# A change to a kernel

A Trainium2 kernel in raw Bass. Each change is traced through the code before it is run; then its result is given, and at the end why.

## The inputs

From the reference program:

~~~python
kernel_name = 'mk_flamingo_gated_d2_seqx_r8_337f64'
~~~

The reference program's inputs, by name, type and shape:

~~~text
x: float32 [16, 64, 512]
ctx_4096: float32 [16, 64, 512]
mask_BxSxS2_ff0: float32 [16, 64, 64]
g_xattn: float32 [2]
g_ffn: float32 [2]
L0_xattn_Wq: float32 [64, 64]
L0_xattn_bq: float32 [64]
L0_xattn_Wk: float32 [64, 64]
L0_xattn_bk: float32 [64]
L0_xattn_Wv: float32 [64, 64]
L0_xattn_bv: float32 [64]
L0_ffn_weight: float32 [512, 512]
L0_ffn_bias: float32 [512]
L0_ffn_centroids: float32 [64, 512]
L0_ffn_assignments: int32 [512]
L1_xattn_wq: float32 [512, 4096]
L1_xattn_wk: float32 [512, 1024]
L1_xattn_wv: float32 [512, 1024]
L1_xattn_wo: float32 [4096, 512]
L1_ffn_w_gate: float32 [256, 512]
L1_ffn_s_wgate: float32 [256]
L1_ffn_w_up: float32 [256, 512]
L1_ffn_s_wup: float32 [256]
L1_ffn_w_down: float32 [512, 256]
L1_ffn_s_wdown: float32 [512]
L1_ffn_inv_gate: float32 [512]
L1_ffn_inv_up: float32 [512]
L1_ffn_inv_inter: float32 [256]
~~~

## The kernel

This version passes the check below. Parts that the changes do not touch are left out, as marked.

~~~python
from contextlib import ExitStack
import numpy as np
import concourse.bass as bass
from concourse import mybir
F32 = mybir.dt.float32
F32R = mybir.dt.float32r
BF16 = mybir.dt.bfloat16
I32 = mybir.dt.int32
ALU = mybir.AluOpType
ACT = mybir.ActivationFunctionType
AX = mybir.AxisListType
P = 128
B, S, D = 16, 64, 512
TOKENS = B * S
TILES = TOKENS // P
KC = D // P
LN_EPS = 1e-5
CLUSTERS = 64
W = CLUSTERS + D
# ... lines 20 to 27 left out
def row_sums(nc, dve, c, t, s_sum, s_mv, n):
    nc.vector.bn_stats(c["bn6"][:, t, :], c["x_sb"][:, t, :]).then_inc(s_sum, 1)
    dve.wait_ge(s_sum, n + 1)
    nc.vector.bn_aggr(c["mv"][:, t, :], c["bn6"][:, t, :]).then_inc(s_mv, 1)
def variance_eps(nc, c, s_var, a=0, b=TILES):
    nc.vector.tensor_scalar(c["veps"][:, a:b], c["mv"][:, a:b, 1], LN_EPS, None, ALU.add).then_inc(s_var, 1)
def inverse_deviation(nc, pool, c, s_var, s_rstd, a=0, b=TILES, n=1):
    pool.wait_ge(s_var, n)
    nc.gpsimd.tensor_tensor(c["rstd"][:, a:b, 0], c["veps"][:, a:b], c["mhalf"][:, a:b], ALU.pow)\
      .then_inc(s_rstd, 1)
def channel_attention(nc, d, c):
    x_sb, ident, tg = c["x_sb"], c["ident"], c["tg"]
# ... lines 40 to 45 left out
    with ExitStack() as ctx:
# ... lines 47 to 50 left out
        def sem(name):
            return ctx.enter_context(nc.semaphore(name))
        w_qk = sb("w_qk", [P, 2, P])
        w_qk_hi = sb("w_qk_hi", [P, 2, P], F32R)
        w_qk_lo = sb("w_qk_lo", [P, 2, P], F32R)
        w_v = sb("w_v", [P, P])
        b_qk = sb("b_qk", [P, 2])
        bv = sb("bv", [P, 2, S])
        xn = sb("xn0", [P, D])
        ctx_two = sb("ctx_two", [P, 2, D])
        ctx_stk = sb("ctx_stk", [P, 2, D], F32R)
        q_stk = sb("q_stk", [P, 2, D], F32R)
        k_hi = sb("k_hi", [P, 2, D], F32R)
        k_lo = sb("k_lo", [P, 2, D], F32R)
        v_sb = sb("v_sb", [P, KC, P])
        prob = sb("prob", [P, 4, D])
        nmax = sb("nmax0", [P, 8])
        zsum = sb("zsum0", [P, 8])
        rz = sb("rz0", [P, 8])
        p_t = sb("p_t", [P, 2, KC, D])
        QK = [bank("QK0"), bank("QK1")]
        RR = [bank("RR0"), bank("RR1"), bank("RR2")]
        TP = [c["PB2"][:, p, :] for p in range(2)]
        OB = c["ROW"]
        s_x = [sem(f"x{t}_loaded") for t in range(TILES)]
        s_wq, s_wv, s_par, s_ctx = sem("w_qk_loaded"), sem("w_v_loaded"), sem("params_loaded"), sem("ctx_loaded")
        s_zero = sem("weights_zeroed")
        s_tg = sem("gates_ready")
        s_sum, s_mv, s_var, s_rstd = sem("sums_ready"), sem("mean_var_ready"), sem("var_ready"), sem("rstd_ready")
        s_wqk, s_chi, s_clo = sem("w_qk_split"), sem("ctx_hi_ready"), sem("ctx_lo_ready")
        s_xn = sem("xn_ready")
        s_qk, qk_hi, qk_free = sem("qk_done"), sem("qk_hi_ready"), sem("qk_free")
        s_v, s_vsb = sem("v_done"), sem("v_ready")
        s_r = sem("r_done")
        s_max, s_exp, s_rz, s_p = sem("max_ready"), sem("exp_done"), sem("rz_ready"), sem("prob_ready")
        s_t, pt_act, pt_dve = sem("t_done"), sem("pt_by_act"), sem("pt_by_dve")
# ... lines 87 to 93 stand in the diff
        def _(sp):
            ctx_b = d["ctx"].rearrange("(t b p) n -> t p b n", b=2, p=S)
            def load_ctx(t):
                for h in range(2):
                    sp.dma_start(ctx_two[S * h:S * h + S, :, :], ctx_b[t, :, :, :]).then_inc(s_ctx, 16)
            load_ctx(0)
            sp.wait_ge(s_zero, 1)
            for b in range(2):
                rows = slice(S * b, S * b + S)
                sp.dma_start(w_v[rows, rows], d["WvT"]).then_inc(s_wv, 16)
            for t in range(TILES):
                sp.dma_start(x_sb[:, t, :], d["x"][P * t:P * t + P, :]).then_inc(s_x[t], 16)
            with sp.Fori(1, TILES) as t:
                sp.wait_ge(s_chi, 2 * t)
                sp.wait_ge(s_clo, 2 * t)
                load_ctx(t)
            sp.dma_start(c["bias0"][:, :], d["bias0"].partition_broadcast(P)).then_inc(c["s_small"], 16)
            sp.dma_start(c["assign_i"][:, :], d["assign"].partition_broadcast(CLUSTERS)).then_inc(c["s_small"], 16)
            sp.dma_start(c["cluster_id"][:, :], d["cluster_ids"]).then_inc(c["s_small"], 16)
            load_ahead(sp, d, c)
        def outside(t):
            return isinstance(t, int) and not 0 <= t < TILES
        def later(t):
            return not (isinstance(t, int) and t == 0)
        @block.scalar
        def _(act):
            act.dma_start(w_qk[:, :, :], d["WqkT"]).then_inc(s_wq, 16)
            act.dma_start(b_qk[:, :], d["b_qk"]).then_inc(s_wq, 16)
            act.dma_start(ident[:, :], d["ident"]).then_inc(s_par, 16)
            for b in range(2):
                act.dma_start(bv[:, b, :], d["bv"].partition_broadcast(P)).then_inc(s_par, 16)
            act.dma_start(tg[:, :], d["gates"].partition_broadcast(P)).then_inc(s_tg, 16)
            def ctx_round(t, b):
                if outside(t):
                    return
                act.wait_ge(s_ctx, 32 * t + 32)
                if later(t):
                    act.wait_ge(s_qk, 4 * t + 2 * b - 2)
                nc.scalar.activation(ctx_stk[:, b, :], ctx_two[:, b, :], ACT.Copy).then_inc(s_chi, 1)
            def qk_round(t, n):
                if outside(t):
                    return
                act.wait_ge(s_qk, 4 * t + n + 1)
                if later(t):
                    act.wait_ge(s_r, 8 * t - 4 + 4 * (n // 2))
                dst, is_k = (k_hi, 1) if n % 2 else (q_stk, 0)
                nc.scalar.activation(dst[:, n // 2, :], QK[n % 2][:, :], ACT.Identity,
                                     bias=b_qk[:, is_k:is_k + 1]).then_inc(qk_hi, 1)
            def exponentials(t, u):
                if outside(t):
                    return
                act.wait_ge(s_max, 8 * t + u + 1)
                if later(t) or u >= 4:
                    act.wait_ge(s_t, 8 * t + u - 3)
                nc.scalar.activation(prob[:, u % 4, :], RR[u % 3][:, :], ACT.Exp,
                                     bias=nmax[:, u:u + 1], accum_out=zsum[:, u:u + 1]).then_inc(s_exp, 1)
            def evacuate(t, u):
                if outside(t):
                    return
                act.wait_ge(s_t, 8 * t + u + 1)
# ... lines 154 to 160 stand in the diff
                    return
                act.wait_ge(s_raw, 16)
                nc.scalar.activation(ctx_hi[:, t, :], ctx_raw[:, t, :], ACT.Copy).then_inc(s_thi, 1)
            def weight_round(t):
                if isinstance(t, int) and not 1 <= t < TILES - 1:
                    return
                act.wait_ge(s_w, 16)
                nc.scalar.activation(w_hi[:, t - 1, :], w_raw[:, t - 1, :], ACT.Copy).then_inc(s_whi, 1)
            def step(i):
                qk_round(i, 3)
                ctx_round(i + 1, 1)
                exponentials(i, 1)
                qk_round(i + 1, 0)
                exponentials(i, 2)
                exponentials(i, 3)
                eighth_round(i)
                weight_round(i)
                exponentials(i, 4)
                evacuate(i, 0)
                exponentials(i, 5)
                qk_round(i + 1, 1)
                evacuate(i, 2)
                exponentials(i, 6)
                exponentials(i, 7)
                evacuate(i, 4)
                qk_round(i + 1, 2)
                ctx_round(i + 2, 0)
                exponentials(i + 1, 0)
                evacuate(i, 6)
            ctx_round(0, 0)
            act.wait_ge(s_wq, 32)
            nc.scalar.activation(w_qk_hi[:, :, :], w_qk[:, :, :], ACT.Copy).then_inc(s_wqk, 1)
            ctx_round(0, 1)
            qk_round(0, 0)
            qk_round(0, 1)
            act.dma_start(c["ctx_raw"][:, :, :], d["ctxT"].rearrange("(k p) n -> p k n", p=P)).then_inc(s_raw, 16)
            act.dma_start(c["w_raw"][:, :, :], d["w_cl"].rearrange("(k p) n -> p k n", p=P)).then_inc(s_w, 16)
            act.wait_ge(s_tg, 16)
            nc.scalar.activation(tg[:, :], tg[:, :], ACT.Tanh).then_inc(s_tg, 1)
            qk_round(0, 2)
            exponentials(0, 0)
            ctx_round(1, 0)
            qk_round(0, 3)
            exponentials(0, 1)
            ctx_round(1, 1)
            exponentials(0, 2)
            exponentials(0, 3)
            qk_round(1, 0)
            eighth_round(0)
            exponentials(0, 4)
            evacuate(0, 0)
            exponentials(0, 5)
            qk_round(1, 1)
            evacuate(0, 2)
            exponentials(0, 6)
            exponentials(0, 7)
            evacuate(0, 4)
            qk_round(1, 2)
            ctx_round(2, 0)
            exponentials(1, 0)
            evacuate(0, 6)
            with act.Fori(1, 6) as i:
# ... lines 223 to 228 stand in the diff
            nc.vector.memset(c["mhalf"][:, :], -0.5).then_inc(s_zero, 1)
# ... lines 230 to 237 stand in the diff
                                        ALU.subtract, ALU.mult).then_inc(s_xn, 1)
            def qk_rest(t, n):
                if outside(t):
                    return
                dve.wait_ge(qk_hi, 4 * t + n + 1)
                b, is_k = n // 2, n % 2
                if is_k:
                    nc.vector.scalar_tensor_tensor(out=k_lo[:, b, :], in0=QK[1][:, :],
                                                   scalar=b_qk[:, 1:2], in1=k_hi[:, b, :],
                                                   op0=ALU.add, op1=ALU.subtract).then_inc(qk_free, 1)
                else:
                    nc.vector.scalar_tensor_tensor(out=q_stk[S:P, b, :], in0=QK[0][S:P, :],
                                                   scalar=b_qk[S:P, 0:1], in1=q_stk[S:P, b, :],
                                                   op0=ALU.add, op1=ALU.subtract).then_inc(qk_free, 1)
            def value(t):
                if outside(t):
                    return
                dve.wait_ge(s_v, t + 1)
                if later(t):
                    dve.wait_ge(s_o, t)
                nc.vector.tensor_tensor(v_sb[:, :, :], OB[:, :].rearrange("p (j c) -> p j c", j=KC),
                                        bv[:, :, :].rearrange("p b c -> p (b c)").unsqueeze(1)
                                        .broadcast_to([P, KC, P]), ALU.add).then_inc(s_vsb, 1)
            def maximum(t, u):
                if outside(t):
                    return
                dve.wait_ge(s_r, 8 * t + u + 1)
                nc.vector.tensor_reduce(nmax[:, u:u + 1], RR[u % 3][:, :], AX.X, ALU.max,
                                        negate=True).then_inc(s_max, 1)
            def inverse(t, u):
                if outside(t):
                    return
                dve.wait_ge(s_exp, 8 * t + u + 1)
                nc.vector.reciprocal(rz[:, u:u + 1], zsum[:, u:u + 1]).then_inc(s_rz, 1)
            def evacuate(t, u):
                if outside(t):
                    return
                dve.wait_ge(s_t, 8 * t + u + 1)
                if later(t):
                    dve.wait_ge(s_o, t)
                nc.vector.tensor_copy(p_t[:, u // 4, :, (u % 4) * P:(u % 4 + 1) * P],
                                      TP[1][:, :].rearrange("p (j t) -> p j t", j=KC))\
                  .then_inc(pt_dve, 1)
            def update(t):
                if outside(t) or isinstance(t, int) and t == TILES - 1:
                    return
                dve.wait_ge(s_o, t + 1)
                nc.vector.scalar_tensor_tensor(out=x_sb[:, t, :], in0=OB[:, :], scalar=tg[:, 0:1],
                                               in1=x_sb[:, t, :], op0=ALU.mult, op1=ALU.add)\
                  .then_inc(s_upd, 1)
            def new_rows(t):
# ... lines 289 to 295 stand in the diff
            def step(i):
                inverse(i, 2)
                inverse(i, 3)
                update(i - 1)
                maximum(i, 4)
                new_rows(i - 1)
                maximum(i, 5)
                evacuate(i, 1)
                inverse(i, 4)
                maximum(i, 6)
                inverse(i, 5)
                maximum(i, 7)
                qk_rest(i + 1, 1)
                evacuate(i, 3)
                inverse(i, 6)
                normalize(i + 1)
                value(i)
                inverse(i, 7)
                evacuate(i, 5)
                maximum(i + 1, 0)
                qk_rest(i + 1, 2)
                evacuate(i, 7)
                maximum(i + 1, 1)
                inverse(i + 1, 0)
                maximum(i + 1, 2)
                qk_rest(i + 1, 3)
                maximum(i + 1, 3)
                inverse(i + 1, 1)
                qk_rest(i + 2, 0)
            dve.wait_ge(s_wqk, 1)
            nc.vector.tensor_tensor(w_qk_lo[:, :, :], w_qk[:, :, :], w_qk_hi[:, :, :], ALU.subtract)\
              .then_inc(s_wqk, 1)
            dve.wait_ge(s_wq, 32)
            for t in range(2):
                old_rows(t)
            dve.wait_ge(s_mv, 2)
            variance_eps(nc, c, s_var, 0, 2)
            qk_rest(0, 0)
# ... lines 334 to 357 stand in the diff
            inverse(0, 4)
            maximum(0, 6)
            inverse(0, 5)
            maximum(0, 7)
            qk_rest(1, 1)
            evacuate(0, 3)
            inverse(0, 6)
            normalize(1)
            dve.wait_ge(s_par, 48)
            value(0)
            inverse(0, 7)
            evacuate(0, 5)
            maximum(1, 0)
            qk_rest(1, 2)
            evacuate(0, 7)
            maximum(1, 1)
            inverse(1, 0)
            maximum(1, 2)
            qk_rest(1, 3)
            maximum(1, 3)
            inverse(1, 1)
            qk_rest(2, 0)
            inverse(1, 2)
            inverse(1, 3)
# ... lines 382 to 394 stand in the diff
            normalize(2)
            value(1)
            inverse(1, 7)
            evacuate(1, 5)
            maximum(2, 0)
            qk_rest(2, 2)
            evacuate(1, 7)
            maximum(2, 1)
            inverse(2, 0)
            maximum(2, 2)
            qk_rest(2, 3)
# ... lines 406 to 412 stand in the diff
            inverse(7, 2)
            inverse(7, 3)
            update(6)
            maximum(7, 4)
            maximum(7, 5)
            evacuate(7, 1)
            inverse(7, 4)
            maximum(7, 6)
            inverse(7, 5)
# ... lines 422 to 437 stand in the diff
                nc.vector.tensor_scalar(c["ctx_raw"][:, t, 0:D], x_sb[:, t, :], mv[:, t, 0:1], rstd[:, t, :],
                                        ALU.subtract, ALU.mult).then_inc(s_lxn, 1)
        @block.gpsimd
        def _(pool):
            def ctx_rest(t, b):
                if outside(t):
                    return
                pool.wait_ge(s_chi, 2 * t + b + 1)
                nc.gpsimd.tensor_tensor(ctx_stk[S:P, b, :], ctx_two[S:P, b, :], ctx_stk[S:P, b, :],
# ... lines 447 to 453 stand in the diff
                    return
                pool.wait_ge(s_thi, t + 1)
                nc.gpsimd.tensor_tensor(ctx_lo[:, t, :], ctx_raw[:, t, :], ctx_hi[:, t, :],
                                        ALU.subtract).then_inc(s_tlo, 1)
            def weight_rest(t):
                if isinstance(t, int) and not 1 <= t < TILES - 1:
                    return
                pool.wait_ge(s_whi, t)
# ... lines 462 to 468 stand in the diff
                                        rz[:, u:u + 1].broadcast_to([P, D]), ALU.mult).then_inc(s_p, 1)
            def step(i):
                probabilities(i - 1, 4)
                weight_rest(i - 1)
                probabilities(i - 1, 5)
                probabilities(i - 1, 6)
                probabilities(i - 1, 7)
                waited((i - 1), s_p, 8 * (i - 1) + 8)
                ctx_rest(i + 1, 0)
                eighth_rest(i - 1)
                probabilities(i, 0)
                waited(i, s_p, 8 * i + 1)
                ctx_rest(i + 1, 1)
                probabilities(i, 1)
                probabilities(i, 2)
                probabilities(i, 3)
            ctx_rest(0, 0)
            ctx_rest(0, 1)
            pool.wait_ge(s_zero, 2)
            inverse_deviation(nc, pool, c, s_var, s_rstd, 0, 2)
            pool.wait_ge(s_rstd, 1)
            probabilities(0, 0)
            pool.wait_ge(s_p, 8 * 0 + 1)
            ctx_rest(1, 0)
            ctx_rest(1, 1)
# ... lines 494 to 500 stand in the diff
            probabilities(0, 7)
            pool.wait_ge(s_p, 8 * 0 + 8)
            ctx_rest(2, 0)
            eighth_rest(0)
            probabilities(1, 0)
            pool.wait_ge(s_p, 8 * 1 + 1)
            ctx_rest(2, 1)
# ... lines 508 to 514 stand in the diff
            inverse_deviation(nc, pool, c, s_var2, s_rstd2, 0, TILES - 1)
        @block.tensor
        def _(pe):
            def project(t, n):
                if outside(t):
                    return
                b, w = n // 2, n % 2
                pe.wait_ge(s_clo, 2 * t + b + 1)
                if later(t) or n >= 2:
                    pe.wait_ge(qk_free, 4 * t + n - 1)
                nc.tensor.matmul(QK[w][:, :], w_qk_lo[:, w, :], ctx_stk[:, b, :], start=True, stop=False)
                nc.tensor.matmul(QK[w][:, :], w_qk_hi[:, w, :], ctx_stk[:, b, :],
                                 start=False, stop=True).then_inc(s_qk, 1)
            def values(t):
                if outside(t):
                    return
                pe.wait_ge(s_xn, t + 1)
                if later(t):
                    pe.wait_ge(s_upd, t)
                else:
                    pe.wait_ge(s_wv, 32)
                for j in range(KC):
                    mm = nc.tensor.matmul(OB[:, j * P:(j + 1) * P], xn[:, j * P:(j + 1) * P], w_v[:, :],
                                          start=True, stop=True)
                mm.then_inc(s_v, 1)
            def scores(t, u):
                if outside(t):
                    return
                b, i = u // 4, u % 4
                if i == 0:
                    pe.wait_ge(qk_free, 4 * t + 2 * b + 2)
                if u >= 3:
                    pe.wait_ge(s_exp, 8 * t + u - 2)
                elif u < 2 and later(t):
                    pe.wait_ge(s_exp, 8 * t + u - 1)
                q = q_stk[:, b, i * P:(i + 1) * P]
                nc.tensor.matmul(RR[u % 3][:, :], q, k_hi[:, b, :], start=True, stop=False)
                nc.tensor.matmul(RR[u % 3][:, :], q, k_lo[:, b, :], start=False, stop=True).then_inc(s_r, 1)
# ... lines 553 to 559 stand in the diff
                    pe.wait_ge(s_par, 48)
                for j in range(KC):
                    mm = nc.tensor.transpose(TP[u % 2][:, j * P:(j + 1) * P],
                                             prob[:, u % 4, j * P:(j + 1) * P], ident[:, :])
                mm.then_inc(s_t, 1)
# ... lines 565 to 572 stand in the diff
                        rows = slice(S * b, S * b + S)
                        mm = nc.tensor.matmul(OB[rows, :], v_sb[:, j, rows], p_t[:, b, j, :],
                                              start=(j == 0), stop=(j == KC - 1))
                mm.then_inc(s_o, 1)
            def step(i):
                transposes(i - 1, 1)
                project(i, 1)
                scores(i - 1, 6)
                scores(i - 1, 7)
                project(i, 2)
                transposes(i - 1, 2)
                transposes(i - 1, 3)
                values(i - 1)
                transposes(i - 1, 4)
                transposes(i - 1, 5)
                scores(i, 0)
                scores(i, 1)
                scores(i, 2)
                transposes(i - 1, 6)
                transposes(i - 1, 7)
                project(i, 3)
                scores(i, 3)
                project(i + 1, 0)
                outputs(i - 1)
                scores(i, 4)
                scores(i, 5)
                transposes(i, 0)
            pe.wait_ge(s_wqk, 2)
            project(0, 0)
            project(0, 1)
            project(0, 2)
            scores(0, 0)
# ... lines 605 to 612 left out
            with pe.Fori(1, 7) as i:
                step(i)
            for i in range(7, 9):
                step(i)
# ... lines 617 to 624 left out
def clustered_linear(nc, d, c):
    x_sb, ident, tg = c["x_sb"], c["ident"], c["tg"]
# ... lines 627 to 632 left out
    with ExitStack() as ctx:
# ... lines 634 to 637 left out
        def sem(name):
            return ctx.enter_context(nc.semaphore(name))
        xn = c["ctx_raw"][:, :, 0:D]
# ... lines 641 to 646 left out
        rz = sb("rz1", [P, 2])
# ... lines 648 to 651 left out
        assign_f = sb("assign_f", [CLUSTERS, D])
        one_hot = sb("one_hot", [CLUSTERS, D])
        selected = sb("selected", [CLUSTERS, P])
        PB2 = c["PB2"]
        TP = [PB2[:, p, :] for p in range(2)]
# ... lines 657 to 661 left out
        s_max, s_maxt, s_exp, s_rz, s_hit = (sem("max_ready"), sem("max_scaled"), sem("exp_done"),
                                             sem("rz_ready"), sem("hits_ready"))
        s_row, s_gate, s_sum = sem("row_hit_ready"), sem("row_gate_ready"), sem("hit_sum_steps")
        s_rstd = sem("last_rstd_ready")
        s_upd, s_bn, s_mv, s_var = sem("last_x_updated"), sem("last_sums"), sem("last_mean_var"), sem("last_var_ready")
# ... lines 667 to 676 left out
        def _(act):
            def split(t, p):
                act.wait_ge(s_t, t + 1)
                nc.scalar.activation(xt_hi[:, p, :, :], TP[p][:, :].rearrange("p (k t) -> p k t", k=KC),
# ... lines 681 to 697 left out
            with act.Fori(1, TILES // 2 - 1) as i:
# ... lines 699 to 704 left out
        def _(dve):
            def normalize(t, p):
                nc.vector.tensor_scalar(xn[:, p, :], x_sb[:, t, :], mv[:, t, 0:1], rstd[:, t, :],
                                        ALU.subtract, ALU.mult).then_inc(s_xn, 1)
            def split(t, p):
                dve.wait_ge(s_hi, t + 1)
                nc.vector.tensor_tensor(xt_lo[:, p, :, :], TP[p][:, :].rearrange("p (k t) -> p k t", k=KC),
                                        xt_hi[:, p, :, :], ALU.subtract).then_inc(s_lo, 1)
            def maximum(t, p):
# ... lines 714 to 717 left out
                nc.vector.tensor_scalar(nmax_t[:, p:p + 1], nmax[:, p:p + 1], INV_TEMPERATURE, None,
                                        ALU.mult).then_inc(s_maxt, 1)
# ... lines 720 to 722 left out
            def bias_b(t, p):
                nc.vector.tensor_tensor(dense[:, t, DENSE_A:D], DB[p][:, 0:HALF],
                                        bias[:, DENSE_A:D], ALU.add).then_inc(s_dense, 1)
            def hit(t, p):
                dve.wait_ge(s_exp, t + 1)
                nc.vector.reciprocal(rz[:, p:p + 1], zsum[:, p:p + 1]).then_inc(s_rz, 1)
                dve.wait_ge(s_rz, t + 1)
                nc.vector.tensor_scalar(hits[:, p, :], e_cl[:, p, :], rz[:, p:p + 1], THRESHOLD,
                                        ALU.mult, ALU.is_gt).then_inc(s_hit, 1)
# ... lines 732 to 734 left out
            def add_hits(t, p):
                nc.vector.tensor_tensor(hit_sum[:, :], hit_sum[:, :], hits[:, p, :], ALU.add)\
                  .then_inc(s_sum, 1)
                dve.wait_ge(s_sum, t + 1)
            last = TILES - 1
            nc.vector.scalar_tensor_tensor(out=x_sb[:, last, :], in0=OB[:, :], scalar=tg[:, 0:1],
                                           in1=x_sb[:, last, :], op0=ALU.mult, op1=ALU.add).then_inc(s_upd, 1)
# ... lines 742 to 748 left out
            row_sums(nc, dve, c, last, s_bn, s_mv, 0)
            dve.wait_ge(s_mv, 1)
            variance_eps(nc, c, s_var, last, TILES)
# ... lines 752 to 766 left out
            dve.wait_ge(s_rstd, 1)
            with dve.Fori(0, TILES // 2 - 2) as i:
# ... lines 769 to 785 left out
            nc.vector.tensor_scalar(row_gate[:, :, 0], row_hit[:, :, 0], tg[:, 2:3], None, ALU.mult)\
              .then_inc(s_gate, 1)
        @block.gpsimd
        def _(pool):
            for place in range(FIRST):
                if place == 1:
                    inverse_deviation(nc, pool, c, s_var, s_rstd, TILES - 1, TILES)
                split_piece(nc, pool, c, 0, place, 0, *NEXT[place][:2])
        @block.tensor
        def _(pe):
            def transposes(t, p, ahead=True):
                if ahead:
                    pe.wait_ge(s_xn, t - 1)
                for k in range(KC):
                    mm = nc.tensor.transpose(TP[p][:, k * P:(k + 1) * P], xn[:, p, k * P:(k + 1) * P],
# ... lines 801 to 817 left out
            with pe.Fori(1, TILES // 2 - 1) as i:
# ... lines 819 to 827 left out
            pe.wait_ge(s_sum, TILES - 1)
# ... lines 829 to 908 left out
def attention_and_swiglu(nc, d, c, out):
    x_sb, ident, tg = c["x_sb"], c["ident"], c["tg"]
# ... lines 911 to 913 left out
    with ExitStack() as ctx:
# ... lines 915 to 918 left out
        def sem(name):
            return ctx.enter_context(nc.semaphore(name))
# ... lines 921 to 925 left out
        wo = [sb(f"wo_{h}", [P, 2, GH, D], F32R) for h in ("hi", "lo")]
# ... lines 927 to 936 left out
        rz = sb("rz2", [P, 4])
# ... lines 938 to 951 left out
        s_masked, s_max, s_exp, s_rz, s_p = (sem("masked_ready"), sem("max_ready"), sem("exp_done"),
# ... lines 953 to 955 left out
        s_sum, s_mv, s_var, s_rstd = sem("sums_ready"), sem("mean_var_ready"), sem("var_ready"), sem("rstd_ready")
        c = c | {"wo": wo}
        magic = sb("magic", [P, 1])
        xb = sb("xb", [P, D], BF16)
# ... lines 960 to 982 left out
        wd = [[x[:, 2, D * k:D * k + D] for k in range(IC)] for x in (ctx_hi, ctx_lo)]
# ... lines 984 to 1005 left out
        def _(sp):
# ... lines 1007 to 1029 left out
            for t in range(TILES):
                sp.wait_ge(s_x, t + 1)
                sp.dma_start(out_t[t, :, :], x_sb[:, t, :]).then_inc(s_out, 16)
# ... lines 1033 to 1045 left out
        def _(pool):
            def split(*piece):
                split_piece(nc, pool, c, *piece)
            def add_linear(t):
                pool.wait_ge(s_gated, t + 1)
                nc.gpsimd.tensor_tensor(x_sb[:, t, :], x_sb[:, t, :], dense[:, t, :], ALU.add)\
# ... lines 1052 to 1062 left out
            inverse_deviation(nc, pool, c, s_var, s_rstd, 0, 4, 1)
            for t in range(5, TILES):
                add_linear(t)
            inverse_deviation(nc, pool, c, s_var, s_rstd, 4, TILES, 2)
# ... lines 1067 to 1085 left out
            def fold_rows():
                pool.wait_ge(c["s_rows"], 96)
                nc.gpsimd.tensor_scalar(row_gu[0], row_gu[0], 0.5, None, ALU.mult).then_inc(s_fold, 1)
                nc.gpsimd.tensor_tensor(row_d, row_d, tg[:, 3:4].broadcast_to([P, D]), ALU.mult).then_inc(s_fold, 1)
            def fold_gate_up(n):
                pool.wait_ge(s_wgu, 32)
                pool.wait_ge(s_fold, 2)
                nc.gpsimd.tensor_tensor(wgu_raw[n], wgu_raw[n], row_gu[n].unsqueeze(1).broadcast_to([P, KC, INNER]),
                                        ALU.mult).then_inc(s_fold, 1)
            def fold_down(k):
                pool.wait_ge(s_wd, 32)
                nc.gpsimd.tensor_tensor(wd_raw[k], wd_raw[k], row_d, ALU.mult).then_inc(s_fold, 1)
# ... lines 1098 to 1104 left out
            def probabilities(N):
                pool.wait_ge(s_rz, N + 1)
                pool.wait_ge(s_t, N - 1)
                nc.gpsimd.tensor_tensor(p_sb[:, N % 2, :, :], e_sb[:, :, :],
                                        rz[:, :].unsqueeze(2).broadcast_to([P, 4, S]), ALU.mult).then_inc(s_p, 1)
            def smooth(t, h):
# ... lines 1111 to 1115 left out
                nc.gpsimd.tensor_tensor(xs[t % 2][:, h, :], xb[:, :], inv_gu[h], ALU.mult).then_inc(s_xs, 1)
# ... lines 1117 to 1124 left out
            def inner_smooth(t):
# ... lines 1126 to 1130 left out
                nc.gpsimd.tensor_tensor(xi[t % 2], ib[:, :], inv_in, ALU.mult).then_inc(s_xi, 1)
# ... lines 1132 to 1135 left out
            def last():
# ... lines 1137 to 1158 left out
                inverse_deviation(nc, pool, c, s_var, s_rstd, 0, 0 + 1, 3 + 0)
# ... lines 1160 to 1162 left out
                inverse_deviation(nc, pool, c, s_var, s_rstd, 1, 1 + 1, 3 + 1)
# ... lines 1164 to 1168 left out
                inverse_deviation(nc, pool, c, s_var, s_rstd, 2, 2 + 1, 3 + 2)
# ... lines 1170 to 1174 left out
                inverse_deviation(nc, pool, c, s_var, s_rstd, 3, 3 + 1, 3 + 3)
# ... lines 1176 to 1183 left out
                inverse_deviation(nc, pool, c, s_var, s_rstd, 4, 4 + 1, 3 + 4)
# ... lines 1185 to 1187 left out
                inverse_deviation(nc, pool, c, s_var, s_rstd, 5, 5 + 1, 3 + 5)
# ... lines 1189 to 1195 left out
                inverse_deviation(nc, pool, c, s_var, s_rstd, 6, 6 + 1, 3 + 6)
# ... lines 1197 to 1200 left out
                inverse_deviation(nc, pool, c, s_var, s_rstd, 7, 7 + 1, 3 + 7)
# ... lines 1202 to 1231 left out
        def _(act):
            def exps(N):
                act.wait_ge(s_max, N + 1)
                if N > base + 10:
                    act.wait_ge(s_p, N)
# ... lines 1237 to 1438 left out
        def _(dve):
            def rope_parts(job, src, is_k, places, last_read):
# ... lines 1441 to 1446 left out
                nc.vector.tensor_tensor(a, v, cos.broadcast_to([P, 8, S]), ALU.mult).then_inc(s_parts, 1)
                for h in range(2):
                    rows, other = slice(S * h, S * h + S), slice(S * (1 - h), S * (1 - h) + S)
                    nc.vector.tensor_tensor(b[other], v[rows], sin[rows].broadcast_to([S, 8, S]), ALU.mult)\
# ... lines 1451 to 1464 left out
            def mask_scores(N, tile):
                dve.wait_ge(s_s, N + 1)
                own = SB_[:, 0:4 * S].rearrange("p (b r k) -> p r b k", b=2, r=2)
                m = mask[:, 2 * tile:2 * tile + 2, :].unsqueeze(1).broadcast_to([P, 2, 2, S])
# ... lines 1469 to 1474 left out
            def inverse(N):
                dve.wait_ge(s_exp, 4 * N + 4)
                nc.vector.reciprocal(rz[:, :], zsum[:, :]).then_inc(s_rz, 1)
            def probabilities(N):
                dve.wait_ge(s_rz, N + 1)
                if N >= 2:
                    dve.wait_ge(s_t, N - 1)
                nc.vector.tensor_tensor(p_sb[:, N % 2, :, :], e_sb[:, :, :],
                                        rz[:, :].unsqueeze(2).broadcast_to([P, 4, S]), ALU.mult).then_inc(s_p, 1)
# ... lines 1484 to 1498 left out
            def accumulate(N, tile):
                dve.wait_ge(s_o, N + 1)
                nc.vector.scalar_tensor_tensor(out=x_sb[:, tile, :], in0=OB[:, :], scalar=tg[:, 1:2],
                                               in1=x_sb[:, tile, :], op0=ALU.mult, op1=ALU.add)\
                  .then_inc(s_acc, 1)
            def gate_linear(t):
                nc.vector.scalar_tensor_tensor(out=dense[:, t, :], in0=dense[:, t, :],
                                               scalar=row_gate[:, t, :], in1=ROW[:, :],
                                               op0=ALU.mult, op1=ALU.mult).then_inc(s_gated, 1)
            def rows(t):
                dve.wait_ge(s_upd, t + 1)
                row_sums(nc, dve, c, t, s_sum, s_mv, t)
            def normalize_x(t):
                nc.vector.tensor_scalar(dense[:, t, :], x_sb[:, t, :], mv[:, t, 0:1], rstd[:, t, :],
                                        ALU.subtract, ALU.mult).then_inc(s_xn, 1)
# ... lines 1514 to 1524 left out
            dve.wait_ge(s_mv, 4)
            variance_eps(nc, c, s_var, 0, 4)
# ... lines 1527 to 1530 left out
            dve.wait_ge(s_rstd, 1)
# ... lines 1532 to 1539 left out
            dve.wait_ge(s_mv, TILES)
            variance_eps(nc, c, s_var, 4, TILES)
            dve.wait_ge(s_tab, 48)
            dve.wait_ge(s_rstd, 2)
# ... lines 1544 to 1575 left out
            def row_stats(t):
                dve.wait_ge(s_acc, base + 8 + t + 1)
                nc.vector.bn_stats(c["bn6"][:, t, :], x_sb[:, t, :]).then_inc(s_sum, 1)
            def mean_var(t):
                dve.wait_ge(s_sum, TILES + t + 1)
                nc.vector.bn_aggr(mv[:, t, :], c["bn6"][:, t, :]).then_inc(s_mv, 1)
            def variance(t):
                dve.wait_ge(s_mv, TILES + t + 1)
                variance_eps(nc, c, s_var, t, t + 1)
            def to_bf16(t):
                dve.wait_ge(s_rstd, 3 + t)
                if t:
                    dve.wait_ge(s_xs, 2 * t)
                nc.vector.tensor_scalar(xb[:, :], x_sb[:, t, :], mv[:, t, 0:1], rstd[:, t, :],
                                        ALU.subtract, ALU.mult).then_inc(s_xb, 1)
# ... lines 1591 to 1594 left out
            def scales(t):
# ... lines 1596 to 1599 left out
                nc.vector.tensor_scalar(sc[:, p, :], am[:, p, :], 1.0 / QMAX, 1e-8, ALU.mult, ALU.max)\
# ... lines 1601 to 1603 left out
            def gate_product(t):
                dve.wait_ge(s_th, t + 1)
                nc.vector.scalar_tensor_tensor(out=th, in0=th, scalar=1.0, in1=GATE,
                                               op0=ALU.add, op1=ALU.mult).then_inc(s_m, 1)
            def product(t):
# ... lines 1609 to 1613 left out
                nc.vector.scalar_tensor_tensor(out=prod, in0=up_bank(t), scalar=sc_gu[:, t % 2:t % 2 + 1],
                                               in1=th, op0=ALU.mult, op1=ALU.mult).then_inc(s_prod, 1)
            def inner_scales(t):
# ... lines 1617 to 1620 left out
                nc.vector.tensor_scalar(sci[:, t % 2:t % 2 + 1], ami[:, :], 1.0 / QMAX, 1e-8, ALU.mult, ALU.max)\
# ... lines 1622 to 1626 left out
            def add_down(t):
                dve.wait_ge(s_dn, t + 1)
                nc.vector.scalar_tensor_tensor(out=x_sb[:, t, :], in0=DN[t % 2][:, :], scalar=sci[:, t % 2:t % 2 + 1],
                                               in1=x_sb[:, t, :], op0=ALU.mult, op1=ALU.add).then_inc(s_x, 1)
# ... lines 1631 to 1795 left out
        def _(pe):
# ... lines 1797 to 1843 left out
            def transposes(N):
                pe.wait_ge(s_p, N + 1)
# ... lines 1846 to 2110 left out
def layer_0(nc, d, c, outer):
    with ExitStack() as ctx:
        def sb(name, shape, dt=F32):
            return ctx.enter_context(nc.sbuf_tensor(name, shape, dt))
        both = c | {
# ... lines 2116 to 2119 left out
            "bias0": sb("bias0", [P, D]),
            "assign_i": sb("assign_i", [CLUSTERS, D], I32),
# ... lines 2122 to 2125 left out
        c["PB2"] = both["PB2"] = outer.enter_context(nc.psum_tensor("PB", [P, 2, 512], F32))
        channel_attention(nc, d, both)
        clustered_linear(nc, d, both)
def program(nc, d, out):
    with ExitStack() as ctx:
        def sb(name, shape, dt=F32):
            return ctx.enter_context(nc.sbuf_tensor(name, shape, dt))
        c = {
            "x_sb": sb("x_sb", [P, TILES, D]),
# ... lines 2135 to 2139 left out
            "bn6": sb("bn6", [P, TILES, 6]),
# ... lines 2141 to 2145 left out
        c |= {
            "wk": [sb(f"wk_{h}", [P, KC, P], F32R) for h in ("hi", "lo")],
            "wv": [sb(f"wv_{h}", [P, KC, 2 * DH], F32R) for h in ("hi", "lo")],
            "wd_raw": nc.alloc_sbuf_tensor_at("wd_raw", [P, INNER // P, D], F32, offset=kv_weights),
            "wgu_raw": nc.alloc_sbuf_tensor_at("wgu_raw", [P, 2, KC, INNER], F32, offset=kv_weights + 4 * D * INNER // P),
# ... lines 2151 to 2154 left out
            "dense": sb("dense", [P, TILES, D]),
# ... lines 2156 to 2166 left out
def layout(i):
    row = lambda a: np.ascontiguousarray(a)
    t = lambda a: np.ascontiguousarray(np.asarray(a).T)
    ctx2 = np.asarray(i["ctx_4096"]).reshape(TOKENS, D)
    cos_q, sin_q = rope_tables(float(DH) ** -0.5)
    cos_k, sin_k = rope_tables(1.0)
    return {
        "x": row(np.asarray(i["x"]).reshape(TOKENS, D)),
# ... lines 2175 to 2195 left out
def kernel(**inputs):
# ... lines 2197 to 2203 left out
    out = nc.dram_tensor("out_0", (TOKENS, D), F32, kind="ExternalOutput").ap()
    program(nc, d, out)
    r = run_bass_kernel_spmd(nc, [arrays], core_ids=[0])
    return r.results[0]["out_0"].reshape(B, S, D)
~~~

## The check

Each version is built for the chip and then run in the instruction-level simulator with its race detector on. The run must end, and the outputs must be finite and agree with the reference within bounds. A version can fail by a data race, a semaphore race, a deadlock, NaN or inf, wrong values, a read of memory that it has not written, or a refusal by the build. The simulator fills memory that was never written with NaN and refuses most reads of bytes that still belong to an earlier tile.

## Change 1, to the kernel above

~~~diff
--- before.py
+++ after.py
@@ -87,7 +87,8 @@
         s_o, s_upd = sem("o_done"), sem("x_updated")
         s_raw, s_thi, s_tlo = sem("ctxT_loaded"), sem("ctxT_hi_ready"), sem("ctxT_lo_ready")
         s_w, s_whi, s_wlo = sem("w_loaded"), sem("w_hi_ready"), sem("w_lo_ready")
-        s_lxn = sem("first_xn_ready")
+        s_new = sem("new_sums_ready")
+        s_lxn, s_plast = sem("first_xn_ready"), sem("last_prob_by_dve")
         s_var2, s_rstd2 = sem("new_var_ready"), sem("new_rstd_ready")
         block = ctx.enter_context(nc.Block())
         @block.sync
@@ -154,7 +155,7 @@
                 if later(t):
                     act.wait_ge(s_o, t)
                 nc.scalar.activation(p_t[:, u // 4, :, (u % 4) * P:(u % 4 + 1) * P],
-                                     TP[0][:, :].rearrange("p (j t) -> p j t", j=KC),
+                                     TP[u % 2][:, :].rearrange("p (j t) -> p j t", j=KC),
                                      ACT.Copy).then_inc(pt_act, 1)
             def eighth_round(t):
                 if outside(t):
@@ -223,6 +224,7 @@
                 step(i)
             for i in range(6, 8):
                 step(i)
+            evacuate(TILES - 1, 7)
         @block.vector
         def _(dve):
             nc.vector.memset(w_v[:, :], 0.0).then_inc(s_zero, 1)
@@ -230,8 +232,8 @@
             def normalize(t):
                 if outside(t):
                     return
-                if isinstance(t, int) and t < 2:
-                    dve.wait_ge(s_rstd, t + 1)
+                if isinstance(t, int) and t <= 4:
+                    dve.wait_ge(s_rstd, 1 + t // 2)
                 if later(t):
                     dve.wait_ge(s_v, t)
                 nc.vector.tensor_scalar(xn[:, :], x_sb[:, t, :], mv[:, t, 0:1], rstd[:, t, :],
@@ -289,7 +291,11 @@
                 if outside(t) or isinstance(t, int) and t == TILES - 1:
                     return
                 dve.wait_ge(s_upd, t + 1)
-                nc.vector.bn_stats(c["bn6"][:, t, :], x_sb[:, t, :]).then_inc(s_sum, 1)
+                nc.vector.bn_stats(c["bn6"][:, t, :], x_sb[:, t, :]).then_inc(s_new, 1)
+            def last_probabilities():
+                dve.wait_ge(s_rz, 8 * TILES - 1)
+                nc.vector.tensor_tensor(prob[:, 2, :], prob[:, 2, :], rz[:, 6:7].broadcast_to([P, D]),
+                                        ALU.mult).then_inc(s_plast, 1)
             def old_rows(t):
                 dve.wait_ge(s_x[t], 16)
                 row_sums(nc, dve, c, t, s_sum, s_mv, t)
@@ -334,24 +340,20 @@
             qk_rest(0, 1)
             old_rows(2)
             maximum(0, 0)
-            old_rows(3)
             qk_rest(0, 2)
             maximum(0, 1)
-            old_rows(4)
             inverse(0, 0)
             maximum(0, 2)
-            old_rows(5)
             qk_rest(0, 3)
             maximum(0, 3)
+            old_rows(3)
+            dve.wait_ge(s_mv, 4)
+            variance_eps(nc, c, s_var, 2, 4)
             normalize(0)
-            old_rows(6)
             inverse(0, 1)
             inverse(0, 2)
             inverse(0, 3)
             maximum(0, 4)
-            old_rows(7)
-            dve.wait_ge(s_mv, TILES)
-            variance_eps(nc, c, s_var, 2, TILES)
             maximum(0, 5)
             qk_rest(1, 0)
             evacuate(0, 1)
@@ -382,13 +384,19 @@
             dve.wait_ge(s_tg, 17)
             update(0)
             maximum(1, 4)
+            old_rows(4)
             new_rows(0)
             maximum(1, 5)
+            old_rows(5)
             evacuate(1, 1)
             inverse(1, 4)
             maximum(1, 6)
+            old_rows(6)
             inverse(1, 5)
             maximum(1, 7)
+            old_rows(7)
+            dve.wait_ge(s_mv, TILES)
+            variance_eps(nc, c, s_var, 4, TILES)
             qk_rest(2, 1)
             evacuate(1, 3)
             inverse(1, 6)
@@ -406,7 +414,9 @@
             maximum(2, 3)
             inverse(2, 1)
             qk_rest(3, 0)
-            with dve.Fori(2, 6) as i:
+            for i in (2, 3):
+                step(i)
+            with dve.Fori(4, 6) as i:
                 step(i)
             for i in range(6, 7):
                 step(i)
@@ -422,16 +432,16 @@
             maximum(7, 7)
             evacuate(7, 3)
             inverse(7, 6)
+            last_probabilities()
+            inverse(7, 7)
             value(7)
-            inverse(7, 7)
             evacuate(7, 5)
             new_rows(TILES - 2)
-            dve.wait_ge(s_sum, 2 * TILES - 1)
+            dve.wait_ge(s_new, TILES - 1)
             for t in range(TILES - 1):
                 nc.vector.bn_aggr(mv[:, t, :], c["bn6"][:, t, :]).then_inc(s_mv, 1)
             dve.wait_ge(s_mv, 2 * TILES - 1)
             variance_eps(nc, c, s_var2, 0, TILES - 1)
-            evacuate(7, 7)
             dve.wait_ge(s_tlo, TILES)
             dve.wait_ge(s_rstd2, 1)
             for t in range(2):
@@ -447,7 +457,7 @@
                                         ALU.subtract).then_inc(s_clo, 1)
                 pool.wait_ge(s_clo, 2 * t + b + 1)
             def waited(t, s, n):
-                if not outside(t):
+                if not outside(t) and not (isinstance(t, int) and t == TILES - 1):
                     pool.wait_ge(s, n)
             def eighth_rest(t):
                 if outside(t):
@@ -462,7 +472,7 @@
                 nc.gpsimd.tensor_tensor(w_lo[:, t - 1, :], w_raw[:, t - 1, :], w_hi[:, t - 1, :], ALU.subtract)\
                   .then_inc(s_wlo, 1)
             def probabilities(t, u):
-                if outside(t):
+                if outside(t) or isinstance(t, int) and (t, u) == (TILES - 1, 6):
                     return
                 pool.wait_ge(s_rz, 8 * t + u + 1)
                 nc.gpsimd.tensor_tensor(prob[:, u % 4, :], prob[:, u % 4, :],
@@ -494,7 +504,7 @@
             probabilities(0, 1)
             probabilities(0, 2)
             probabilities(0, 3)
-            inverse_deviation(nc, pool, c, s_var, s_rstd, 2, TILES, 2)
+            inverse_deviation(nc, pool, c, s_var, s_rstd, 2, 4, 2)
             probabilities(0, 4)
             probabilities(0, 5)
             probabilities(0, 6)
@@ -508,7 +518,9 @@
             probabilities(1, 1)
             probabilities(1, 2)
             probabilities(1, 3)
-            with pool.Fori(2, 7) as i:
+            step(2)
+            inverse_deviation(nc, pool, c, s_var, s_rstd, 4, TILES, 3)
+            with pool.Fori(3, 7) as i:
                 step(i)
             for i in range(7, 9):
                 step(i)
@@ -553,7 +565,13 @@
             def transposes(t, u):
                 if outside(t):
                     return
-                pe.wait_ge(s_p, 8 * t + u + 1)
+                if isinstance(t, int) and t == TILES - 1 and u >= 6:
+                    if u == 6:
+                        pe.wait_ge(s_plast, 1)
+                    else:
+                        pe.wait_ge(s_p, 8 * TILES - 1)
+                else:
+                    pe.wait_ge(s_p, 8 * t + u + 1)
                 if later(t) or u >= 2:
                     pe.wait_ge(pt_dve if u % 2 else pt_act, 4 * t + u // 2)
                 if not later(t) and not u:
@@ -565,8 +583,9 @@
             def outputs(t):
                 if outside(t):
                     return
-                pe.wait_ge(pt_act, 4 * t + 4)
-                pe.wait_ge(pt_dve, 4 * t + 4)
+                moved = isinstance(t, int) and t == TILES - 1
+                pe.wait_ge(pt_act, 4 * t + 4 + moved)
+                pe.wait_ge(pt_dve, 4 * t + 4 - moved)
                 pe.wait_ge(s_vsb, t + 1)
                 for j in range(KC):
                     for b in range(2):
~~~

### Trace

1. The hunks, in order.
 - Semaphores `s_new` and `s_plast` are added.
 - ACT `evacuate` reads `TP[u % 2]` instead of `TP[0]`; ACT gains `evacuate(TILES - 1, 7)` after its last step.
 - `normalize` waits `s_rstd >= 1 + t // 2` for t <= 4.
 - `new_rows` increments `s_new`, not `s_sum`; `last_probabilities` on DVE touches `prob[:, 2, :]` and `rz[:, 6:7]`.
 - `old_rows(3)` moves after `maximum(0, 3)`, with `variance_eps(…, 2, 4)`; rows 4 to 7 move into round 1, with `variance_eps(…, 4, TILES)`.
 - DVE steps 2 and 3 are unrolled, leaving `Fori(4, 6)`.
 - DVE tail: `last_probabilities()` is added, `inverse(7, 7)` precedes `value(7)`, the wait becomes `s_new`, and `evacuate(7,7)` goes.
 - Pool: `waited` skips t = 7, `probabilities` skips (7, 6), the deviation is split 2..4 and 4..8, step 2 is unrolled.
 - PE: `transposes(7, 6)` and `(7, 7)` wait differently; `outputs(7)` counts are shifted.

2. Sums. `row_sums` waits `s_sum >= n + 1`. With `new_rows(0)` now between `old_rows(4)` and `old_rows(5)`, would `s_sum` be counted wrongly? `new_rows` raises `s_new` only, so `old_rows(5)` waits 6 and exactly rows 0..5 have raised `s_sum`. New rows run for t = 0 in round 1, 1..5 in steps 2..6 and 6 in the tail: 7 increments, and the tail waits `TILES - 1` = 7. The old constant 15 was 8 + 7, which agrees.

3. Reuse of `bn6`. `new_rows(0)` overwrites `bn6[:, 0]`, read by `bn_aggr` of row 0. DVE has already passed `s_mv >= 4`. `new_rows(1)` onward come after `s_mv >= TILES` in round 1. The tail wait `s_mv >= 15` is 8 + 7. Updates of `x_sb[:, t]` follow the `s_sum` waits of the original rows.

4. Variance and rstd. `variance_eps` raises `s_var` to 1 (columns 0..2), 2 (2..4), 3 (4..8). Each reads `mv` after a wait: `s_mv` 2, 4, 8. Pool waits 1, 2 and 3 through argument n and raises `s_rstd` to 1, 2, 3. `normalize` waits: t = 0 and 1 need 1, t = 2 and 3 need 2, t = 4 needs 3. Columns 0..1, 2..3 and 4..7 match those values. Is `normalize(4)` called with an int? It is in `step(3)`, now unrolled by `for i in (2, 3)`. `normalize(5)` first occurs in the Fori at i = 4, behind the wait of 3 on the same engine. Covered on every trip.

5. Could these waits form a cycle? Pool's second deviation follows `probabilities(0, 3)`, needing `inverse(0, 3)`. DVE issues `variance_eps(2, 4)` before that, and `normalize(0)` needs only the first deviation. `normalize(2)` in round 1 comes later. Pool's third deviation follows `step(2)`, ending in `probabilities(2, 3)`, which needs `s_rz` 20; DVE supplies that at the start of `step(2)`, while `normalize(4)` waits in `step(3)`. `s_var` 3 was raised in round 1. The x loads are all issued by SP before its Fori, so `old_rows(3)` to `(7)` depend on no later work. No cycle.

6. Unrolled Pool step 2: `weight_rest(1)` passes its range test and `eighth_rest(1)` waits `s_thi` 2, as the loop's first trip did. The Fori goes on at 3.

7. `veps` and `rstd` overwritten in the tail: DVE's `s_var2` write covers `veps` 0..6 after DVE passed `s_rstd` 3, so Pool's reads are over. Pool's second `rstd` write waits `s_var2`, which lies behind the normalizations in DVE's strict FIFO. The wait `s_mv >= 15` also sits between.

8. `last_probabilities`. `prob[:, 2, :]` is slot 6 % 4. The wait `s_rz >= 63` is met by `inverse(7, 6)`, number 56 + 7; `inverse(7, 7)` is issued later. This is needed, since the Trainium skill's VectorE page says the pipeline drain alone does not make a same-engine read-after-write safe. The exponentials' write of the slot is ordered by the `s_exp >= 63` wait in `inverse(7, 6)`. That exponential itself waited `s_t >= 59`, i.e. `transposes(7, 2)`, which waited on Pool's write of that slot. Both inputs are full-partition SBUF, and `rz[:, 6:7].broadcast_to([P, D])` has the right shape.

9. Does Pool also multiply (7, 6)? `step(8)` passes t = 7 as an int, so it returns. Pool's `s_p` ends: (7,4) 61, (7,5) 62, (7,7) 63. `transposes(7, 6)` waits `s_plast` 1; `transposes(7, 7)` waits `s_p` 8 * 8 - 1 = 63. `step(8)` also uses int 7 on PE. The skipped `waited` values are 57 in step 7 and 64 in step 8. They precede `ctx_rest(8, 1)` and `ctx_rest(9, 0)`, both outside; a kept wait of 64 could not be met.

10. Evacuation of u = 7. ACT waits `s_t >= 64` and `s_o >= 7`, then reads `TP[1]` and writes `p_t[:, 1, :, 3P:4P]`. `TP[1]` was last read by DVE in `evacuate(7, 5)`, increment 31 of `pt_dve`; `transposes(7, 7)` waits `pt_dve >= 28 + 3` = 31 before overwriting, and ACT waits for that transpose. No two engines meet on the bank. Other ACT calls have even u and keep `TP[0]`. `pt_act` ends at 33 and `pt_dve` at 31; `outputs(7)` waits 33 and 31. In the Fori `moved` is False, so waits stay 4t + 4.

11. Tail order for deadlock. `inverse(7, 7)` needs exp 64, which needs `s_max` 64 and `s_t` 60. `transposes(7, 3)` needs `s_p` 60 and `pt_dve` 29, both earlier. PE then runs `values(7)`, needing `s_upd` 7 and `s_xn` 8, both issued earlier by DVE. ACT's `evacuate(7, 4)` gives `pt_act` 31, releasing `transposes(7, 6)` with `s_plast`; DVE's `evacuate(7, 5)` releases `transposes(7, 7)`. DVE's remaining tail waits, `s_tlo` 8 and `s_rstd2` 1, depend on Pool, whose step 8 needs only `s_rz` 64 and `s_thi` 8. Everything drains.

12. Weighing. No count disagrees, and two further semaphores are a small addition. The riskiest new access is DVE's in-place multiply of `prob[:, 2, :]`, closed by `dve.wait_ge(s_rz, 8 * TILES - 1)` before it and `pe.wait_ge(s_plast, 1)` after it. The printed lines point to a pass.

Verdict before the run: it passes the check (chance of passing: 92 in 100).

### Result

The version passed the check. It also gave the right result on a Trainium2 chip.

## Why change 1 passed

A near version deadlocked:

~~~text
DeadlockException: Deadlock detected!
simulate(): machine quiescent with 5 timeline(s) still parked — deadlock:
  The program has branches, so an instruction said to be still to come may never run.
  Core 0: PL is stuck at I-1168 (EventSemaphore, just before kernel.py:466): prob_ready (Sem141) is 63 and must be >= 64. Everything found on this core that adds to it has run; PL I-1166 (TensorTensor, kernel.py:478) is the last in program order.
[cut]
~~~

From that version to this one:

~~~diff
--- before.py
+++ after.py
@@ -458,5 +458,5 @@
                 pool.wait_ge(s_clo, 2 * t + b + 1)
             def waited(t, s, n):
-                if not outside(t):
+                if not outside(t) and not (isinstance(t, int) and t == TILES - 1):
                     pool.wait_ge(s, n)
             def eighth_rest(t):
~~~

The place that could most easily have broken is the Pool count on `s_p`. `probabilities` now returns for (7, 6), because `last_probabilities` multiplies `prob[:, 2, :]` on DVE and raises `s_plast` instead. Pool therefore makes 8 * 8 - 1 = 63 increments of `s_p`. In `step(8)`, `waited((i - 1), s_p, 8 * (i - 1) + 8)` would ask for 64. The added test `not (isinstance(t, int) and t == TILES - 1)` drops that wait. Nothing needs it: the next call, `ctx_rest(9, 0)`, returns at once.

The near version lacks only that test. Its message shows Pool stuck with "prob_ready (Sem141) is 63 and must be >= 64" and every increment found already run, so the total itself is short by one. The call is likely the one in `step(8)`; the other skipped wait, 57 in `step(7)`, can be met. Pool would then never reach `inverse_deviation(nc, pool, c, s_var2, s_rstd2, 0, TILES - 1)`, which DVE's `s_rstd2` wait needs.

PE follows the same shift: `transposes(7, 6)` waits `s_plast`, and `transposes(7, 7)` waits `s_p` 63. The deciding rule comes from the code and the message: a wait above the sum of all increments never ends.

The trace in hindsight. The forecast was right. Step 9 decided it: it counted `s_p` to 63, named the skipped waits as 57 and 64, and said that "a kept wait of 64 could not be met", which is what the near version's message shows. Step 10's shift to 33 and 31 for `outputs(7)` and step 11's drain order also recount correctly. The result settles the doubt of step 5 about a cycle among the deviation waits: the run ended, and the chip gave the right result.

To carry over. When one of several counted instructions moves to another engine and another semaphore, recount the old semaphore's final total and compare every remaining wait on it, including waits in a step past the last tile that guard calls which do nothing.
